# A change to a kernel

A Trainium2 kernel in raw Bass. Each change is traced through the code before it is run; then its result is given, and at the end why.

## The inputs

From the reference program:

~~~python
kernel_name = 'mk_adj_preln_d1_adj_256_38f0bc'
_drawn_inputs = setup_inputs
def setup_inputs(seed: int = 0):
    np.random.seed(seed)
    _w = jnp.asarray
    def _rec_inputs():
        import jax
        import jax.numpy as jnp
        _gk = jax.random.key(seed)
        x = -0.000929 + 1 * jax.random.normal(jax.random.fold_in(_gk, 1), (8192, 256), jnp.float32)
        _a = jax.random.bernoulli(jax.random.fold_in(_gk, 2), 0.000976562, (8192, 8192))
        _a = jnp.logical_or(_a, jnp.swapaxes(_a, -1, -2))
        _a = jnp.logical_or(_a, jnp.eye(8192, dtype=bool))
        adj = _a.astype(jnp.int32)
        return x, adj
    x, adj = _rec_inputs()
    def _L0_gnn_setup():
        import jax, jax.numpy as jnp
        import numpy as np
        HEADS = 4
        OUT_DIM = 64
        NEG_SLOPE = 0.2
        key = jax.random.key(seed)
        k1, k2, k3, k4 = jax.random.split(key, 4)
        n, in_dim = (4096, 256)
        x = jax.random.normal(k1, (n, in_dim), dtype=jnp.float32)
        adj = jax.random.randint(k2, (n, n), 0, 2, dtype=jnp.int32)
        W = jax.random.normal(k3, (in_dim, HEADS * OUT_DIM), dtype=jnp.float32) * 0.05
        att = jax.random.normal(k4, (HEADS, 2 * OUT_DIM), dtype=jnp.float32) * 0.05
        return {'x': x, 'adj': adj, 'W': W, 'att': att}
    _L0_gnn_all = _L0_gnn_setup()
    _L0_gnn_in = {k: v for k, v in _L0_gnn_all.items() if k in ('W', 'att', )}
    del _L0_gnn_all
    return {
        "x": x,
        "adj": adj,
        "L0_gnn_W": _L0_gnn_in["W"],
        "L0_gnn_att": _L0_gnn_in["att"],
    }
def setup_inputs(seed=0):
    import zlib
    import numpy as np
    out = dict(_drawn_inputs(seed))
    spreads = {}
    factors = {'L0_gnn_att': 3.781}
    for name, (base, spread) in spreads.items():
        noise = np.random.default_rng([zlib.crc32(name.encode()), seed]).standard_normal(out[name].shape)
        drawn = base * np.exp(spread * noise) if base else spread * noise
        out[name] = jnp.asarray(drawn.astype(out[name].dtype))
    for name, factor in factors.items():
        out[name] = (out[name] * factor).astype(out[name].dtype)
    return out
~~~

## The kernel

This version passes the check below. Parts that the changes do not touch are left out, as marked.

~~~python
import concourse.bass as bass
from concourse import mybir
from contextlib import ExitStack
def gat_kernel(nc: bass.Bass, x: bass.AP, adj: bass.AP, W: bass.AP, att: bass.AP, out: bass.AP):
    f32, f16, bf16 = mybir.dt.float32, mybir.dt.float16, mybir.dt.bfloat16
    f8, u8, u16, u32, i32 = (mybir.dt.float8e5, mybir.dt.uint8, mybir.dt.uint16, mybir.dt.uint32,
                             mybir.dt.int32)
    ALU, ACT, AX = mybir.AluOpType, mybir.ActivationFunctionType, mybir.AxisListType
    P = 128
    N, C = x.shape
    H = att.shape[0]
    D = att.shape[1] // 2
    KC = C // P
    WE = C + 2 * H
    PAIR = 2 * P
    NT = N // PAIR
    NR = N // P
    IT = 8
    F = IT * P
    NI = N // F
    G1 = D + 1
    GW = 2 * G1
    GP = 136
    DVE_CMP = (3, 5, 7)
    BT = 8
    NB = NT // BT
    SLOTT = 2
    NS = BT // SLOTT
    NC = 8
    NM = 4
    XB = SLOTT * 2 * 2 * GP * 2
    METAW = SLOTT * 3
    NPB = 4
    QR = 16
    TILE_AT = [t for t in range(3, NT) if t % 8 != 1]
    EARLY = len(TILE_AT)
    BEHIND = (NT - EARLY) // 2
    PKB = XB + 4 * METAW
    CT = 4
    NCH = NT // CT
    HUGE = 2.0 ** 80
    LEAST = 2.0 ** -40
    LEAK = 0.2
    EPS = 1e-5
    BITS = 0x78787878
    SIGNS = 0x80808080
    TWOS = 0x40404040
    pack = nc.dram_tensor("pack", [H, NS * NB, P, PKB], u8).ap()
    srow = nc.dram_tensor("srow", [H, N], f32).ap()
    x_t = x.rearrange("(t p b) c -> p t b c", p=P, b=2)
    out_t = out.rearrange("(t p b) c -> p t b c", p=P, b=2)
    adj_t = adj.rearrange("(t p b) j -> p t b j", p=P, b=2)
    ctx = ExitStack()
    with ctx:
        def sb(name, shape, dt):
            return ctx.enter_context(nc.sbuf_tensor(name, shape, dt))
        def sem(name):
            return ctx.enter_context(nc.semaphore(name))
        adjT = sb("adjT", [P, 2, NT, 2 * F], u8)
        raw = sb("raw", [P, 2, IT, PAIR], i32)
        nat = sb("nat", [P, 2, IT, PAIR], u8)
        wslot = sb("wslot", [P, NS, PKB], u8)
        plus = sb("plus", [P, NC, 2 * F], u8)
        minus = sb("minus", [P, NM, 2 * F], u8)
        srep = sb("srep", [P, 2, F], f32)
        bias = sb("bias", [P, H, NR], f32)
        hbias = sb("hbias", [P, 2, NR], f32)
# ... lines 68 to 71 left out
        coef = sb("coef", [P, NI * H + 1, IT, 2], f32)
# ... lines 73 to 77 left out
        scr = plus[:, :, :].rearrange("p a b -> p (a b)").bitcast(f32)
# ... lines 79 to 88 left out
        meta = osc[:, KC * WE:KC * WE + H * 16 * METAW].rearrange("p (h s w) -> p h s w", h=H, w=METAW)
        stats = osc[:, 1168:1168 + 6 * NR].rearrange("p (r s) -> p r s", s=6)
        mean, var, nmr, tmp, std, rstd = (osc[:, 1552 + NR * k:1552 + NR * (k + 1)] for k in range(6))
        asc = accs[:, :, :].rearrange("p a b -> p (a b)")
        sd = asc[:, 0:2 * H * NR].rearrange("p (k r) -> p k r", k=2 * H)
        vv = asc[:, 512:1024].rearrange("p (m h r) -> p m h r", m=2, h=H)
        gg = asc[:, 1024:1536].rearrange("p (m h r) -> p m h r", m=2, h=H)
        pw = asc[:, 1536:1792]
        pat = asc[:, 1792:1856]
        pat_b = pat.bitcast(f8)
        den = [w.bitcast(f16).rearrange("p (m h r) -> p m h r", m=2, h=H) for w in (asc[:, 768:1024], pw)]
        rawb = raw[:, :, :, :].rearrange("p s i j -> p (s i j)").bitcast(u8)
        packs = [wslot[:, 0:2, :], wslot[:, 2:4, :]] + [
            bytes_.rearrange("p (k b) -> p k b", k=2) for bytes_ in (
                minus[:, :, :].rearrange("p a b -> p (a b)")[:, 912 * 4:912 * 4 + 2 * PKB],
                rawb[:, IT * PAIR * 4:IT * PAIR * 4 + 2 * PKB])]
        assert NPB == len(packs) and KC * WE + H * 16 * METAW <= 912
        cmax, dmax, negd, neg2d, cg, wn2, wnorm = (small[:, 4 * k:4 * k + 4] for k in range(7))
        eps = small[:, 28:29]
        warm = small[:, 29:30]
        acc = ctx.enter_context(nc.psum_tensor("acc", [P, 6, 512], f32))
        tp = ctx.enter_context(nc.psum_tensor("tp", [P, 2, F], bf16))
        def group(m, r):
            return acc[:, 3 * m + r // 3, (r % 3) * GP:(r % 3) * GP + GW]
        def rows_in(bank):
            return range(3 * (bank % 3), min(3 * (bank % 3) + 3, IT))
        w_ld, att_ld = sem("w_ld"), sem("att_ld")
        x_ld = [sem(f"x_ld{k}") for k in range(4)]
        raw_ld = [sem(f"raw_ld{k}") for k in range(2)]
        const_rdy, wext_rdy = sem("const_rdy"), sem("wext_rdy")
        norm_rdy, nmax_rdy, nsq_rdy = sem("norm_rdy"), sem("nmax_rdy"), sem("nsq_rdy")
        stats_rdy, var_rdy, std_rdy, rstd_rdy = sem("stats_rdy"), sem("var_rdy"), sem("std_rdy"), sem("rstd_rdy")
        hn_rdy = sem("hn_rdy")
        hT_ps = sem("hT_ps")
        hT_rdy = sem("hT_rdy")
        h_ps = sem("h_ps")
        h_rdy = sem("h_rdy")
        sd_rdy = sem("sd_rdy")
        nat_rdy = sem("nat_rdy")
        tp_rdy = sem("tp_rdy")
        adjT_rdy = sem("adjT_rdy")
        turned = [sem("turned0"), sem("turned1")]
        dseq = sem("dseq")
        dmax_rdy, D_rdy, nD_rdy = sem("dmax_rdy"), sem("D_rdy"), sem("nD_rdy")
        v_rdy, ex_rdy, coef_rdy, g_rdy = sem("v_rdy"), sem("ex_rdy"), sem("coef_rdy"), sem("g_rdy")
        sT_ps, sT_rdy, sT_st = sem("sT_ps"), sem("sT_rdy"), sem("sT_st")
        x32_rdy = sem("x32_rdy")
        hi_rdy = sem("hi_rdy")
        lo_rdy, lo_ps, lom_rdy = sem("lo_rdy"), sem("lo_ps"), sem("lom_rdy")
        nident_rdy = sem("nident_rdy")
        meta_cp = sem("meta_cp")
        pk_st = [sem(f"pk_st{k}") for k in range(NPB)]
        w_slot = [sem(f"w_slot{k}") for k in range(NS)]
        s_ld = [sem("s_ld0"), sem("s_ld1")]
        bias_rdy, hb_rdy = sem("bias_rdy"), [sem("hb_rdy0"), sem("hb_rdy1")]
        cmp_act, cmp_dve = sem("cmp_act"), sem("cmp_dve")
        plus_rdy, masks_rdy = sem("plus_rdy"), sem("masks_rdy")
        steps = sem("steps")
# ... lines 147 to 150 left out
        fin, pseq, x_ok = sem("fin"), sem("pseq"), [sem("x_ok0"), sem("x_ok1")]
        x_in, o_st, gate = sem("x_in"), sem("o_st"), sem("gate")
        def weights_of(s, m):
            return packs[s][:, :, 0:XB].bitcast(f16).rearrange("p k (r m g) -> p k r m g", m=2, g=GP)[:, :, :, m, :]
        def lows(s):
            return acc[:, 2 * (s % 2):2 * (s % 2) + 2, 0:CT * D]
        block = ctx.enter_context(nc.Block())
        def hold(eng, s, v):
            eng.wait_ge(s, v)
            eng.sem_inc(gate, 1)
        def chunk(c4, s):
            return c4 // (NCH // NPB), (c4 % (NCH // NPB)) * (2 * NPB) + 2 * s
        def blocks(eng, body):
            with eng.Fori(0, NI - 1) as ib:
                heads(eng, ib, *body(ib))
            last_block(eng, *body(NI - 1))
        def last_block(eng, at_head, at_body):
            for k in range(H):
                g = (NI - 1) * H + k
                at_head(g, k % 2)
                if k == 0:
                    for tb in range(NB):
                        at_body(k % 2, g, tb, tb == 0, tb < BEHIND)
                else:
                    at_body(k % 2, g, 0, True, False)
                    with eng.Fori(1, NB) as tb:
                        at_body(k % 2, g, tb, False, False)
        def heads(eng, ib, at_head, at_body):
            with eng.Fori(0, H // 2) as hp:
                for odd in range(2):
                    g = ib * H + hp * 2 + odd
                    at_head(g, odd)
                    at_body(odd, g, 0, True)
                    with eng.Fori(1, NB) as tb:
                        at_body(odd, g, tb, False)
        @block.sync
        def _(sp):
# ... lines 188 to 193 left out
            def load_tile(j, s):
                for b in range(2):
                    sp.dma_start(raw[:, s, :, :].rearrange("p (t b) j -> p t b j", b=2)[:, :, b, :],
                                 adj_t[:, bass.ds((j // NT) * (IT // 2), IT // 2), b,
                                       bass.ds((j % NT) * PAIR, PAIR)]
                                 ).then_inc(raw_ld[s], 16)
            def load_raw(m2, s):
                load_tile(m2 * 2 + s, s)
            with sp.Fori(0, EARLY // 2) as m2:
                for s in range(2):
                    sp.wait_ge(nat_rdy, m2 * 2 + (s + 1))
                    load_raw(m2, s)
            sp.wait_ge(nat_rdy, EARLY + 1)
            load_tile(EARLY, 0)
            sp.wait_ge(sT_rdy, 1)
            sp.dma_start(srow.rearrange("h (r q) -> r h q", q=P),
                         sTs[0:NR, :].rearrange("r (h q) -> r h q", h=H)).then_inc(sT_st, 16)
            sp.wait_ge(sT_st, 16)
            sp.dma_start(srep[:, 0, :], srow[0, 0:F].partition_broadcast(P)).then_inc(s_ld[0], 16)
            def store_pack(c4, s):
                hold(sp, hi_rdy, c4 * (2 * NPB) + (2 * s + 10))
                hold(sp, lo_rdy, c4 * NPB + (s + 5))
                hold(sp, lom_rdy, c4 * NPB + (s + 3))
                hold(sp, meta_cp, c4 * (3 * NPB) + (3 * s + 3))
                h, first_slot = chunk(c4, s)
                sp.dma_start(pack[h, bass.ds(first_slot, 2), :, :].rearrange("k p b -> p k b"),
                             packs[s]).then_inc(pk_st[s], 16)
            with sp.Fori(0, H * NCH // NPB - 1) as c4:
                for s in range(NPB):
                    store_pack(c4, s)
            for s in range(NPB):
                store_pack(H * NCH // NPB - 1, s)
                if s > 0 and s < 3:
                    sp.wait_ge(pk_st[s - 1], 16 * (H * NCH // NPB + 1))
                    for k in range(2 * s - 2, 2 * s):
                        sp.dma_start(wslot[:, k, :], pack[0, k, :, :]).then_inc(w_slot[k], 16)
            sp.wait_ge(pk_st[3], 16 * (H * NCH // NPB + 1))
            load_tile(EARLY + 1, 1)
            def body(ib):
                def at_head(g, odd):
                    nxt = (g + 1) % (NI * H)
                    hold(sp, steps, g * NT + NC)
                    sp.dma_start(srep[:, 1 - odd, :],
                                 srow[nxt % H, bass.ds((nxt // H) * F, F)].partition_broadcast(P)
                                 ).then_inc(s_ld[1 - odd], 16)
                def at_body(odd, g, tb, first, prep=True):
                    n = g * NB + tb
                    def more(s):
                        if prep:
                            hold(sp, nat_rdy, n * 2 + (EARLY + s + 3))
                            hold(sp, plus_rdy, n * BT + 1)
                            m2 = n + EARLY // 2
                            sp.dma_start_transpose(
                                adjT[:, (m2 // (NT // 2)) % 2, (m2 % (NT // 2)) * 2 + s, :].bitcast(u16).rearrange(
                                    "p (i r) -> p i r", i=IT),
                                nat[:, s, :, :].rearrange("p i j -> p (i j)").bitcast(u16)).then_inc(turned[s], 16)
                            if not (isinstance(n, int) and n + EARLY // 2 + 1 == NI * NT // 2):
                                load_raw(n + (EARLY // 2 + 1), s)
                    def refill(s):
                        nxt = n + 1
                        hold(sp, steps, n * BT + (SLOTT * (s + 1) + NC))
                        sp.dma_start(wslot[:, s, :], pack[(nxt // NB) % H, (nxt % NB) * NS + s, :, :]
                                     ).then_inc(w_slot[s], 16)
# ... lines 257 to 261 left out
                    refill(3)
                return at_head, at_body
            blocks(sp, body)
            for s in range(NS):
                sp.wait_ge(w_slot[s], 16 * (NI * H * NB + 1))
            for s in range(2):
                sp.wait_ge(raw_ld[s], 32 * (NI * NT // 2))
                sp.wait_ge(turned[s], 16 * ((NI * NT - EARLY) // 2 + 1))
            sp.wait_ge(s_ld[0], 16 * (NI * H // 2 + 1))
        @block.gpsimd
        def _(pool):
            pool.memset(ident[:, :], 0.0).then_inc(pseq, 1)
            pool.memset(identb[:, :], 0.0).then_inc(pseq, 1)
            pool.memset(ones, 1.0).then_inc(const_rdy, 1)
            pool.memset(wslot[:, :, :].rearrange("p s b -> p (s b)").bitcast(u32), 0).then_inc(const_rdy, 1)
            pool.memset(coef[:, 0, :, :], 1.0).then_inc(const_rdy, 1)
            for a, b in ((912, 1168), (1936, 2048)):
                pool.memset(osc[:, a:b], 0.0).then_inc(const_rdy, 1)
            pool.wait_ge(pseq, 2)
            pool.affine_select(out=ident[:, :], in_=ident[:, :], compare_op=ALU.not_equal, fill=1.0, base=0,
                               pattern=[[-1, P]], channel_multiplier=1).then_inc(const_rdy, 1)
            pool.affine_select(out=identb[:, :], in_=identb[:, :], compare_op=ALU.not_equal, fill=1.0, base=0,
                               pattern=[[-1, P]], channel_multiplier=1).then_inc(const_rdy, 1)
            pool.wait_ge(dmax_rdy, 1)
            pool.partition_all_reduce(dmax, cmax, P, bass.bass_isa.ReduceOp.max).then_inc(D_rdy, 1)
            pool.wait_ge(g_rdy, 1)
            gg1 = gg.rearrange("p m h r -> p (m h r)")
            den1 = [t.rearrange("p m h r -> p (m h r)") for t in den]
            hs = meta.rearrange("p h s w -> p (h s) w")
            dd = vv[:, 0, :, :].rearrange("p h (s w) -> p (h s) w", w=2 * SLOTT)
            pool.tensor_copy(den1[0], gg1).then_inc(pseq, 1)
            pool.tensor_scalar(hs[:, :, 0:2 * SLOTT], dd, -1.0, None, ALU.mult).then_inc(pseq, 1)
            pool.tensor_copy(hs[:, :, 2 * SLOTT:METAW].bitcast(u16).rearrange("p s (k c) -> p s k c", c=2),
                             pat.bitcast(u16).rearrange("p (s k) -> p s k", k=SLOTT).unsqueeze(3)
                             .broadcast_to([P, H * NS * NB, SLOTT, 2])).then_inc(pseq, 1)
            pool.wait_ge(pseq, 5)
            pool.tensor_tensor(den1[1], gg1, den1[0], ALU.subtract).then_inc(pseq, 1)
            pool.wait_ge(pseq, 6)
            pool.wait_ge(nat_rdy, EARLY + 2)
            with pool.Fori(0, H * NCH // NPB) as c4:
                for s in range(NPB):
                    h, first_slot = chunk(c4, s)
                    hold(pool, pk_st[s], c4 * 16 + 16)
                    pool.tensor_copy(packs[s][:, :, XB:PKB].bitcast(u32),
                                     meta[:, h, bass.ds(first_slot, 2), :].bitcast(u32)).then_inc(meta_cp, 1)
                    for part in range(2):
                        pool.tensor_copy(
                            packs[s][:, :, 0:XB].bitcast(f16).rearrange(
                                "p k (r m g) -> p k r m g", m=2, g=GP)[:, :, :, :, part * G1 + D],
                            den[part][:, :, h, bass.ds(first_slot * (2 * SLOTT), 2 * CT)].rearrange(
                                "p m (k r) -> p k r m", k=2)).then_inc(meta_cp, 1)
            pool.tensor_scalar(bias[:, :, :].rearrange("p h (s w) -> p (h s) w", w=2 * SLOTT), dd, HUGE, None,
                               ALU.mult).then_inc(bias_rdy, 1)
            pool.wait_ge(bias_rdy, 1)
            for buf in range(2):
                pool.tensor_copy(hbias[:, buf, :], bias[:, buf, :]).then_inc(hb_rdy[buf], 1)
            pool.wait_ge(meta_cp, 3 * H * NCH)
            pool.wait_ge(hb_rdy[1], 1)
            pool.wait_ge(x32_rdy, H * NCH)
            pool.memset(accs[:, :, :], 1.0).then_inc(out_rdy, 6)
            cf = coef[:, 1:, :, 0]
            pool.wait_ge(coef_rdy, 1)
            pool.tensor_scalar(cf, cf, 2.0 ** -12, None, ALU.mult).then_inc(coef_rdy, 1)
            def rows_of(t, g, b):
                return t[:, bass.ds((g // H) * (IT // 2), IT // 2), b, bass.ds((g % H) * D, D)]
            def load_x(g, buf):
                for b in range(2):
                    pool.dma_start(osb[:, buf, b::2, :], rows_of(x_t, g, b)).then_inc(x_in, 16)
            def store_out(g, buf):
                for b in range(2):
                    pool.dma_start(rows_of(out_t, g, b), osb[:, buf, b::2, :]).then_inc(o_st, 16)
            def head_bias(g, buf):
                pool.tensor_copy(hbias[:, buf, :], bias[:, g % H, :]).then_inc(hb_rdy[buf], 1)
            pool.memset(osb[:, 1, :, :], 0.0).then_inc(x_ok[1], 1)
            load_x(0, 0)
# ... lines 337 to 352 left out
            for g in range(NI * H - 2, NI * H):
                pool.wait_ge(fin, g + 2)
                store_out(g, g % 2)
            pool.wait_ge(o_st, NI * H * 32)
        @block.scalar
        def _(act):
            def deviations(k):
                act.wait_ge(var_rdy, k + 1)
                rows = slice(QR * k, QR * (k + 1))
                act.activation(std[:, rows], var[:, rows], ACT.Sqrt).then_inc(std_rdy, 1)
            def normalise(r):
                if r % QR == 0:
                    act.wait_ge(rstd_rdy, r // QR + 1)
                act.wait_ge(hT_ps, r + 1)
                act.activation(hn[:, r % 2, :], hsb[:, r, :], ACT.Relu, bias=nmr[:, r:r + 1],
                               scale=rstd[:, r:r + 1]).then_inc(hn_rdy, 1)
            def store_h(r):
                act.wait_ge(h_ps, r + 3)
                act.activation(hsb[:, r, :], acc[:, 2 + r % 4, 0:C], ACT.Copy).then_inc(h_rdy, 1)
            def store_T(j):
                act.wait_ge(tp_rdy, j + 3)
                act.activation(adjT[:, 0, j, :].bitcast(bf16), tp[:, j % 2, :], ACT.Copy).then_inc(adjT_rdy, 1)
            deviations(0)
            for r in range(2):
                normalise(r)
            for t in range(NT):
                if t == QR // 2 - 2:
                    act.wait_ge(nmax_rdy, 1)
                    act.activation(wnorm, wn2, ACT.Sqrt, scale=float(C)).then_inc(nsq_rdy, 1)
                if t % (QR // 2) == 6 and t < NT - QR // 2:
                    deviations(t // (QR // 2) + 1)
# ... lines 384 to 388 left out
                act.activation(sd[:, :, 2 * t:2 * t + 2], acc[:, bank:bank + 2, C:WE].rearrange("p b k -> p k b"),
                               ACT.Copy).then_inc(sd_rdy, 1)
                if t - 1 in TILE_AT:
                    store_T(TILE_AT.index(t - 1))
# ... lines 393 to 395 left out
            for h in range(H):
                act.activation(vv[:, 0, h, :], sd[:, H + h, :], ACT.Exp, bias=negd[:, h:h + 1]).then_inc(v_rdy, 1)
                act.activation(vv[:, 1, h, :], sd[:, H + h, :], ACT.Exp, bias=neg2d[:, h:h + 1],
                               scale=LEAK).then_inc(v_rdy, 1)
            act.wait_ge(ex_rdy, 2)
            cf = coef[:, 1:, :, :].rearrange("p g r m -> p (g r m)")
            act.activation(cf, cf, ACT.Exp).then_inc(coef_rdy, 1)
            with act.Fori(0, H * NCH // NPB) as c4:
                for s in range(NPB):
                    act.wait_ge(pk_st[s], c4 * 16 + 16)
                    act.wait_ge(x32_rdy, c4 * NPB + (s + 1))
                    for m in (1, 0):
                        act.activation(weights_of(s, m)[:, :, :, 0:D],
                                       x32[:, s, m, :, :].rearrange("p (k r) g -> p k r g", k=2),
                                       ACT.Copy).then_inc(hi_rdy, 1)
                    act.wait_ge(lo_ps, c4 * NPB + (s + 5))
                    act.activation(weights_of(s, 1)[:, :, :, G1:G1 + D],
                                   lows(s).rearrange("p k (r g) -> p k r g", g=D),
                                   ACT.Copy, scale=-1.0).then_inc(lom_rdy, 1)
            def at_head(g, odd):
                hold(act, s_ld[odd], (g // 2) * 16 + 16)
                hold(act, hb_rdy[odd], g // 2 + 1)
            def at_body(odd, g, tb, sums=False):
                n = g * NB + tb
                for tt in range(BT):
# ... lines 421 to 423 left out
                    for b in range(2):
                        if b == 0 or tt not in DVE_CMP:
                            ins = act.activation(cm[:, :, b].bitcast(mybir.dt.int8), srep[:, odd, :],
                                                 ACT.Identity, bias=hbias[:, odd, r + b:r + b + 1],
                                                 scale=HUGE)
                    ins.then_inc(cmp_act, 1)
                    if sums and tt == 4:
                        sums_out(g)
            def to_next(g, odd):
                for tb in range(1, NB):
                    at_body(odd, g, tb)
                at_head(g + 1, 1 - odd)
                at_body(1 - odd, g + 1, 0, True)
            def sums_out(g):
                act.wait_ge(num_rdy, g + 1)
                for k in range(6):
                    if k < 5:
                        act.wait_ge(bank_done, g * (5 * NB) + (k + 1))
                    else:
                        act.wait_ge(steps, g * NT + NC)
                    first_row = IT * (k // 3) + rows_in(k)[0]
                    m = len(rows_in(k))
                    act.activation(accs[:, first_row:first_row + m, :],
                                   acc[:, k, 0:m * GP].rearrange("p (a g) -> p a g", a=m)[:, :, 0:GW],
                                   ACT.Copy).then_inc(out_rdy, 1)
            act.wait_ge(lo_rdy, H * NCH + NPB)
            at_head(0, 0)
# ... lines 451 to 459 left out
        def _(dve):
            own = [0]
            def link(ins):
                own[0] += 1
                ins.then_inc(dseq, 1)
                dve.wait_ge(dseq, own[0])
# ... lines 466 to 470 left out
            for k in range(KC):
                wk = wext[:, k, 0:C].rearrange("p (h d) -> p h d", h=H)
                link(dve.tensor_tensor(wt4, wk.unsqueeze(2).broadcast_to([P, H, 2, D]), at4, ALU.mult))
                ins = dve.tensor_reduce(wext[:, k, C:WE].rearrange("p (s h) -> p h s", s=2), wt4, AX.X, ALU.add)
                ins.then_inc(wext_rdy, 1)
                dve.wait_ge(wext_rdy, k + 1)
            dve.tensor_tensor(wsq, wext[:, :, 0:C], wext[:, :, 0:C], ALU.mult).then_inc(wext_rdy, 1)
            def row_stats(r):
                dve.bn_stats(stats[:, r, :], hsb[:, r, :]).then_inc(stats_rdy, 1)
            def variances(k):
                dve.wait_ge(stats_rdy, QR * (k + 1))
                rows = slice(QR * k, QR * (k + 1))
                me, ve, mo, vo = (stats[:, rows, c] for c in (1, 2, 4, 5))
                mn, v, t = mean[:, rows], var[:, rows], tmp[:, rows]
                dve.tensor_tensor(mn, me, mo, ALU.add)
                link(dve.tensor_tensor(t, me, mo, ALU.subtract))
                link(dve.tensor_tensor(t, t, t, ALU.mult))
                link(dve.tensor_tensor(v, ve, vo, ALU.add))
                link(dve.scalar_tensor_tensor(out=v, in0=t, scalar=C / 4.0, in1=v, op0=ALU.mult, op1=ALU.add))
                dve.tensor_scalar(v, v, 1.0 / C, EPS, ALU.mult, ALU.add).then_inc(var_rdy, 1)
            def reciprocals(k):
                dve.wait_ge(var_rdy, k + 1)
                dve.wait_ge(std_rdy, k + 1)
                rows = slice(QR * k, QR * (k + 1))
                mn, v, t, q = mean[:, rows], var[:, rows], tmp[:, rows], rstd[:, rows]
                link(dve.reciprocal(q, std[:, rows]))
                link(dve.tensor_tensor(t, q, q, ALU.mult))
                link(dve.tensor_tensor(t, t, v, ALU.mult))
                link(dve.tensor_scalar(t, t, -0.5, 1.5, ALU.mult, ALU.add))
                link(dve.tensor_tensor(q, q, t, ALU.mult))
                dve.scalar_tensor_tensor(out=nmr[:, rows], in0=mn, scalar=-0.5, in1=q, op0=ALU.mult,
                                         op1=ALU.mult).then_inc(rstd_rdy, 1)
            dve.wait_ge(x_ld[0], 16)
            for r in range(QR):
                row_stats(r)
            variances(0)
            reciprocals(0)
            dve.wait_ge(norm_rdy, 1)
            dve.tensor_reduce(wn2, acc[:, 5, 0:C].rearrange("p (h d) -> p h d", h=H), AX.X,
                              ALU.max).then_inc(nmax_rdy, 1)
            def convert(j, s, half):
                if half == 0:
                    dve.wait_ge(raw_ld[s], (j // 2 + 1) * 32)
                    dve.wait_ge(tp_rdy, j + 1)
                rows = slice(half * IT // 2, (half + 1) * IT // 2)
                ins = dve.tensor_scalar(nat[:, s, rows, :], raw[:, s, rows, :], 0.0, float(0xF8), ALU.is_gt, ALU.mult)
                if half == 1:
                    ins.then_inc(nat_rdy, 1)
            def convert_next(n, s):
                dve.wait_ge(raw_ld[s], n * 32 + (EARLY // 2 + 1) * 32)
                dve.wait_ge(turned[s], n * 16 + 16)
                dve.tensor_scalar(nat[:, s, :, :], raw[:, s, :, :], 0.0, float(0xF8), ALU.is_gt,
                                  ALU.mult).then_inc(nat_rdy, 1)
            def copy_hT(r, b):
                dve.wait_ge(hT_ps, r + 3)
                dve.wait_ge(h_ps, r + 1)
                dve.tensor_copy(hnT[:, b, :], acc[:, b, 0:C]).then_inc(hT_rdy, 1)
            for t in range(NT):
                k, u = t // (QR // 2) + 1, t % (QR // 2)
                more = list(range(QR * k + 3 * u, QR * k + min(3 * u + 3, QR))) if k < NR // QR else []
                if more and u == 0:
                    dve.wait_ge(x_ld[k], 16)
                for b in range(2):
                    copy_hT(2 * t + b, b)
                    if t in TILE_AT:
                        convert(TILE_AT.index(t), TILE_AT.index(t) % 2, b)
                    for r in more[b::2]:
                        row_stats(r)
                if k < NR // QR and u == 5:
                    variances(k)
                if k < NR // QR and u == 6:
                    reciprocals(k)
                if t == QR // 2:
                    dve.wait_ge(nsq_rdy, 1)
                    link(dve.tensor_scalar(cg, wnorm, 1.0, None, ALU.max))
                    link(dve.reciprocal(cg, cg))
            dve.wait_ge(sd_rdy, NT + 2)
            dve.tensor_reduce(cmax, sd[:, H:2 * H, :], AX.X, ALU.max).then_inc(dmax_rdy, 1)
            dve.wait_ge(sT_ps, 1)
            dve.tensor_scalar(sTs[0:NR, :].bitcast(u32), acc[0:NR, 4, 0:H * P].bitcast(u32), 1, 1,
                              ALU.logical_shift_right, ALU.logical_shift_left).then_inc(sT_rdy, 1)
            dve.tensor_scalar(ident[:, :], ident[:, :], -1.0, None, ALU.mult).then_inc(nident_rdy, 1)
            dve.wait_ge(D_rdy, 1)
            dve.tensor_scalar(negd, dmax, -1.0, None, ALU.mult).then_inc(nD_rdy, 1)
            dve.tensor_scalar(neg2d, dmax, -LEAK, None, ALU.mult).then_inc(nD_rdy, 1)
            def scaled_rows(c4, s):
                h, first_slot = chunk(c4, s)
                dve.wait_ge(hi_rdy, c4 * (2 * NPB) + (2 * s + 2))
                dve.wait_ge(lo_rdy, c4 * NPB + (s + 1))
                dve.wait_ge(lo_ps, c4 * NPB + (s + 1))
                r = first_slot * (2 * SLOTT)
                dve.tensor_tensor(
                    x32[:, s, :, :, :],
                    hsb[:, bass.ds(r, 2 * CT), bass.ds(h * D, D)].unsqueeze(1)
                    .broadcast_to([P, 2, 2 * CT, D]),
                    gg[:, :, h, bass.ds(r, 2 * CT)].unsqueeze(3).broadcast_to([P, 2, 2 * CT, D]),
                    ALU.mult).then_inc(x32_rdy, 1)
            cf = coef[:, 1:, :, :]
            for h in range(H):
                ins = dve.tensor_scalar(cf[:, h::H, :, 0], sd[:, h, :].rearrange("p (i r) -> p i r", r=IT),
                                        dmax[:, h:h + 1], 1.0 - LEAK, ALU.add, ALU.mult)
            link(ins)
            dve.tensor_scalar(cf[:, :, :, 1], cf[:, :, :, 0], -1.0, 0.0, ALU.mult, ALU.min).then_inc(ex_rdy, 1)
            dve.wait_ge(ex_rdy, 1)
            dve.tensor_scalar(cf[:, :, :, 0], cf[:, :, :, 0], 0.0, None, ALU.min).then_inc(ex_rdy, 1)
            for h in range(H):
                dve.wait_ge(v_rdy, 2 * h + 2)
                dve.tensor_scalar(gg[:, 0, h, :], vv[:, 0, h, :], cg[:, h:h + 1], 2.0 ** 27, ALU.mult, ALU.mult)
                dve.tensor_scalar(gg[:, 1, h, :], vv[:, 1, h, :], cg[:, h:h + 1], 2.0 ** 15, ALU.mult, ALU.mult)
            v0 = vv[:, 0, :, :].rearrange("p h r -> p (h r)")
            link(dve.tensor_scalar(pat_b, v0, 2.0 ** -28, 2.0 ** 15, ALU.max, ALU.mult, saturate=False))
            link(dve.tensor_scalar(pat.bitcast(u32), pat.bitcast(u32), BITS, None, ALU.bitwise_and))
            link(dve.tensor_copy(pw, pat_b))
            link(dve.tensor_scalar(pw.bitcast(u32), pw.bitcast(u32), 0x7F800000, None, ALU.bitwise_xor))
            g0 = gg[:, 0, :, :].rearrange("p h r -> p (h r)")
            link(dve.tensor_tensor(g0, g0, pw, ALU.mult))
            dve.wait_ge(h_rdy, NR + 4)
            dve.wait_ge(const_rdy, 7)
            dve.wait_ge(sT_st, 16)
            scaled_rows(0, 0)
            scaled_rows(0, 1)
            dd = sd[:, H:2 * H, :].rearrange("p h (s w) -> p (h s) w", w=2 * SLOTT)
            mag = vv[:, 0, :, :].rearrange("p h (s w) -> p (h s) w", w=2 * SLOTT)
            sgn = pw.rearrange("p (s w) -> p s w", w=2 * SLOTT)
            dve.tensor_scalar(sgn.bitcast(u32), dd.bitcast(u32), 31, 31, ALU.logical_shift_right,
                              ALU.logical_shift_left)
            link(dve.tensor_scalar(mag.bitcast(u32), dd.bitcast(u32), 0x7FFFFFFF, None, ALU.bitwise_and))
            link(dve.tensor_scalar(mag, mag, LEAST, None, ALU.max))
            link(dve.scalar_tensor_tensor(out=mag.bitcast(u32), in0=mag.bitcast(u32), scalar=1,
                                          in1=sgn.bitcast(u32), op0=ALU.bitwise_or, op1=ALU.bitwise_or))
            dve.tensor_scalar(pat.bitcast(u32), pat.bitcast(u32), SIGNS, None, ALU.bitwise_or).then_inc(g_rdy, 1)
            w4 = 2 * SLOTT
            def low_parts(c4, s):
                dve.wait_ge(x32_rdy, c4 * NPB + (s + 1))
                dve.wait_ge(hi_rdy, c4 * (2 * NPB) + (2 * s + 10))
                parts = weights_of(s, 0)
                dve.tensor_tensor(parts[:, :, :, G1:G1 + D],
                                  x32[:, s, 0, :, :].rearrange("p (k r) g -> p k r g", k=2),
                                  parts[:, :, :, 0:D], ALU.subtract).then_inc(lo_rdy, 1)
            def pack_four(c4, last):
                for s in range(NPB):
                    if s < 2:
                        scaled_rows(c4, s + 2)
                    elif not last:
                        scaled_rows(c4 + 1, s - 2)
                    low_parts(c4, s)
# ... lines 617 to 619 left out
            def body(ib):
                def at_body(odd, g, tb, first, prep=True):
                    n = g * NB + tb
                    def compare(tt):
                        s = tt // SLOTT
                        j = 2 * (tt % SLOTT) + 1
                        dve.wait_ge(w_slot[s], n * 16 + 16)
                        dve.wait_ge(steps, n * BT + (tt + 1))
                        dve.tensor_scalar(plus[:, tt % NC, :].rearrange("p (f b) -> p f b", b=2)[:, :, 1],
                                          srep[:, odd, :], wslot[:, s, XB:PKB].bitcast(f32)[:, j:j + 1],
                                          float(0x7F), ALU.is_le, ALU.add).then_inc(cmp_dve, 1)
                    def plus_mask(tt):
                        s = tt // SLOTT
# ... lines 633 to 636 left out
                        if tt in DVE_CMP:
                            dve.wait_ge(cmp_dve, n * len(DVE_CMP) + (DVE_CMP.index(tt) + 1))
                        masked = plus[:, tt % NC, :].bitcast(u32)
                        dve.scalar_tensor_tensor(out=masked, in0=masked,
                                                 scalar=wslot[:, s, XB:PKB].bitcast(u32)[:, j:j + 1],
                                                 in1=adjT[:, ib % 2, tb * BT + tt, :].bitcast(u32),
                                                 op0=ALU.bitwise_and, op1=ALU.bitwise_and).then_inc(plus_rdy, 1)
                    def minus_mask(tt):
                        dve.wait_ge(plus_rdy, n * BT + (tt + 1))
                        dve.wait_ge(steps, n * BT + (tt + 1 + NC - NM))
                        dve.tensor_scalar(minus[:, tt % NM, :].bitcast(u32), plus[:, tt % NC, :].bitcast(u32),
                                          1, TWOS, ALU.logical_shift_right, ALU.bitwise_and).then_inc(masks_rdy, 1)
# ... lines 649 to 672 left out
                def at_head(g, odd):
                    hold(dve, s_ld[odd], (g // 2) * 16 + 16)
                return at_head, at_body
            pm = accs[:, :, 0:G1].rearrange("p (m r) g -> p r m g", m=2)
            def epilogue(g, odd, step):
                if step == 0:
                    dve.wait_ge(out_rdy, g * 6 + 6)
                    dve.tensor_tensor(accs[:, :, 0:G1], accs[:, :, 0:G1], accs[:, :, G1:GW],
                                      ALU.add).then_inc(added, 1)
                if step == 1:
                    dve.wait_ge(added, g + 1)
                    mp = accs[:, :, 0:G1].rearrange("p (m r) g -> p m r g", m=2)
                    dve.tensor_tensor(mp, mp, coef[:, g, :, :].rearrange("p r m -> p m r").unsqueeze(3)
                                      .broadcast_to([P, 2, IT, G1]), ALU.mult).then_inc(scaled, 1)
                if step == 2:
                    dve.wait_ge(scaled, g + 1)
                    dve.tensor_tensor(pm[:, :, 0, :], pm[:, :, 0, :], pm[:, :, 1, :], ALU.add).then_inc(joined, 1)
                if step == 3:
                    dve.wait_ge(joined, g + 1)
                    dve.reciprocal(rden[:, :], pm[:, :, 0, D]).then_inc(rden_rdy, 1)
                if step == 4:
                    dve.wait_ge(rden_rdy, g + 1)
                    dve.tensor_tensor(num[:, :, :], pm[:, :, 0, 0:D],
                                      rden[:, :].unsqueeze(2).broadcast_to([P, IT, D]),
                                      ALU.mult).then_inc(num_rdy, 1)
                if step == 5:
                    dve.wait_ge(num_rdy, g + 2)
                    dve.wait_ge(x_ok[1 - odd], g // 2 + 1)
                    head = osb[:, 1 - odd, :, :]
                    dve.tensor_tensor(head, head, num[:, :, :], ALU.add).then_inc(fin, 1)
            dve.wait_ge(adjT_rdy, EARLY + 2)
            dve.wait_ge(coef_rdy, 2)
            dve.wait_ge(pk_st[2], 16 * (H * NCH // NPB + 1))
            blocks(dve, body)
            for step in range(6):
                epilogue(NI * H, 0, step)
        @block.tensor
        def _(pe):
            for s in (hT_ps, h_ps, tp_rdy):
# ... lines 712 to 728 left out
            for k in range(KC):
                ins = pe.matmul(acc[:, 5, 0:C], ones, wsq[:, k, :], start=(k == 0), stop=(k == KC - 1))
            ins.then_inc(norm_rdy, 1)
            def transpose_adj(j, slot, bank):
                pe.wait_ge(nat_rdy, j + 3)
                pe.wait_ge(adjT_rdy, j + 1)
                for i in range(IT):
                    ins = pe.transpose(tp[:, bank, i * P:(i + 1) * P], nat[:, slot, i, :].bitcast(bf16), identb[:, :])
                ins.then_inc(tp_rdy, 1)
            def transpose_row(r, b):
                pe.wait_ge(hn_rdy, r + 1)
                pe.wait_ge(hT_rdy, r + 1)
                for k in range(KC):
                    ins = pe.transpose(acc[:, b, k * P:(k + 1) * P], hn[:, b, k * P:(k + 1) * P], ident[:, :])
                ins.then_inc(hT_ps, 1)
            def project(t):
                r, u = 2 * t, t % 2
# ... lines 746 to 816 left out
def kernel(**inputs):
# ... lines 818 to 823 left out
    for name in ('x', 'adj', 'L0_gnn_W', 'L0_gnn_att'):
        a = _np.ascontiguousarray(inputs[name])
        arrays[f"in_{name}_dram"] = a
        args.append(nc.dram_tensor(f"in_{name}_dram", a.shape, _mybir.dt.from_np(a.dtype), kind="ExternalInput").ap())
    o = nc.dram_tensor("out_0_dram", inputs['x'].shape, _mybir.dt.float32, kind="ExternalOutput").ap()
# ... lines 829 to 832 left out
~~~

## The check

Each version is built for the chip and then run in the instruction-level simulator with its race detector on. The run must end, and the outputs must be finite and agree with the reference within bounds. A version can fail by a data race, a semaphore race, a deadlock, NaN or inf, wrong values, a read of memory that it has not written, or a refusal by the build. The simulator fills memory that was never written with NaN and refuses most reads of bytes that still belong to an earlier tile.

## Change 1, to the kernel above

~~~diff
--- before.py
+++ after.py
@@ -94,14 +94,18 @@
         vv = asc[:, 512:1024].rearrange("p (m h r) -> p m h r", m=2, h=H)
         gg = asc[:, 1024:1536].rearrange("p (m h r) -> p m h r", m=2, h=H)
         pw = asc[:, 1536:1792]
+        dsep, sgns = scr[:, 2048:2304], scr[:, 2304:2560]
         pat = asc[:, 1792:1856]
         pat_b = pat.bitcast(f8)
         den = [w.bitcast(f16).rearrange("p (m h r) -> p m h r", m=2, h=H) for w in (asc[:, 768:1024], pw)]
         rawb = raw[:, :, :, :].rearrange("p s i j -> p (s i j)").bitcast(u8)
-        packs = [wslot[:, 0:2, :], wslot[:, 2:4, :]] + [
-            bytes_.rearrange("p (k b) -> p k b", k=2) for bytes_ in (
-                minus[:, :, :].rearrange("p a b -> p (a b)")[:, 912 * 4:912 * 4 + 2 * PKB],
-                rawb[:, IT * PAIR * 4:IT * PAIR * 4 + 2 * PKB])]
+        early = [raw[:, 0, :, :], raw[:, 1, :, :], srep[:, :, :].rearrange("p a f -> p (a f)").bitcast(i32)
+                 .rearrange("p (i j) -> p i j", j=PAIR)]
+        packs = [wslot[:, 0:2, :],
+                 minus[:, :, :].rearrange("p a b -> p (a b)")[:, 912 * 4:912 * 4 + 2 * PKB]
+                 .rearrange("p (k b) -> p k b", k=2),
+                 wslot[:, 2:4, :],
+                 rawb[:, IT * PAIR * 4:IT * PAIR * 4 + 2 * PKB].rearrange("p (k b) -> p k b", k=2)]
         assert NPB == len(packs) and KC * WE + H * 16 * METAW <= 912
         cmax, dmax, negd, neg2d, cg, wn2, wnorm = (small[:, 4 * k:4 * k + 4] for k in range(7))
         eps = small[:, 28:29]
@@ -115,6 +119,8 @@
         w_ld, att_ld = sem("w_ld"), sem("att_ld")
         x_ld = [sem(f"x_ld{k}") for k in range(4)]
         raw_ld = [sem(f"raw_ld{k}") for k in range(2)]
+        a_ld = [[sem(f"a_ld{k}_{b}") for b in range(2)] for k in range(3)]
+        half_rdy = sem("half_rdy")
         const_rdy, wext_rdy = sem("const_rdy"), sem("wext_rdy")
         norm_rdy, nmax_rdy, nsq_rdy = sem("norm_rdy"), sem("nmax_rdy"), sem("nsq_rdy")
         stats_rdy, var_rdy, std_rdy, rstd_rdy = sem("stats_rdy"), sem("var_rdy"), sem("std_rdy"), sem("rstd_rdy")
@@ -130,6 +136,7 @@
         turned = [sem("turned0"), sem("turned1")]
         dseq = sem("dseq")
         dmax_rdy, D_rdy, nD_rdy = sem("dmax_rdy"), sem("D_rdy"), sem("nD_rdy")
+        mag_rdy, gg_rdy, den_rdy, meta_rdy = sem("mag_rdy"), sem("gg_rdy"), sem("den_rdy"), sem("meta_rdy")
         v_rdy, ex_rdy, coef_rdy, g_rdy = sem("v_rdy"), sem("ex_rdy"), sem("coef_rdy"), sem("g_rdy")
         sT_ps, sT_rdy, sT_st = sem("sT_ps"), sem("sT_rdy"), sem("sT_st")
         x32_rdy = sem("x32_rdy")
@@ -199,10 +206,12 @@
                                  ).then_inc(raw_ld[s], 16)
             def load_raw(m2, s):
                 load_tile(m2 * 2 + s, s)
-            with sp.Fori(0, EARLY // 2) as m2:
-                for s in range(2):
-                    sp.wait_ge(nat_rdy, m2 * 2 + (s + 1))
-                    load_raw(m2, s)
+            for j in range(EARLY):
+                for b in range(2):
+                    if j >= 3:
+                        sp.wait_ge((half_rdy, nat_rdy)[b], j - 2 + 2 * b)
+                    sp.dma_start(early[j % 3].rearrange("p (t b) j -> p t b j", b=2)[:, :, b, :],
+                                 adj_t[:, 0:IT // 2, b, j * PAIR:(j + 1) * PAIR]).then_inc(a_ld[j % 3][b], 16)
             sp.wait_ge(nat_rdy, EARLY + 1)
             load_tile(EARLY, 0)
             sp.wait_ge(sT_rdy, 1)
@@ -223,9 +232,11 @@
                     store_pack(c4, s)
             for s in range(NPB):
                 store_pack(H * NCH // NPB - 1, s)
-                if s > 0 and s < 3:
+                if s % 2 == 1:
                     sp.wait_ge(pk_st[s - 1], 16 * (H * NCH // NPB + 1))
-                    for k in range(2 * s - 2, 2 * s):
+                    if s == 3:
+                        sp.wait_ge(pk_st[1], 16 * (H * NCH // NPB + 1))
+                    for k in range(s - 1, s + 1):
                         sp.dma_start(wslot[:, k, :], pack[0, k, :, :]).then_inc(w_slot[k], 16)
             sp.wait_ge(pk_st[3], 16 * (H * NCH // NPB + 1))
             load_tile(EARLY + 1, 1)
@@ -265,7 +276,7 @@
             for s in range(NS):
                 sp.wait_ge(w_slot[s], 16 * (NI * H * NB + 1))
             for s in range(2):
-                sp.wait_ge(raw_ld[s], 32 * (NI * NT // 2))
+                sp.wait_ge(raw_ld[s], 32 * ((NI * NT - EARLY) // 2))
                 sp.wait_ge(turned[s], 16 * ((NI * NT - EARLY) // 2 + 1))
             sp.wait_ge(s_ld[0], 16 * (NI * H // 2 + 1))
         @block.gpsimd
@@ -284,19 +295,11 @@
                                pattern=[[-1, P]], channel_multiplier=1).then_inc(const_rdy, 1)
             pool.wait_ge(dmax_rdy, 1)
             pool.partition_all_reduce(dmax, cmax, P, bass.bass_isa.ReduceOp.max).then_inc(D_rdy, 1)
+            cf = coef[:, 1:, :, 0]
+            pool.wait_ge(coef_rdy, 1)
+            pool.tensor_scalar(cf, cf, 2.0 ** -12, None, ALU.mult).then_inc(coef_rdy, 1)
             pool.wait_ge(g_rdy, 1)
-            gg1 = gg.rearrange("p m h r -> p (m h r)")
-            den1 = [t.rearrange("p m h r -> p (m h r)") for t in den]
-            hs = meta.rearrange("p h s w -> p (h s) w")
-            dd = vv[:, 0, :, :].rearrange("p h (s w) -> p (h s) w", w=2 * SLOTT)
-            pool.tensor_copy(den1[0], gg1).then_inc(pseq, 1)
-            pool.tensor_scalar(hs[:, :, 0:2 * SLOTT], dd, -1.0, None, ALU.mult).then_inc(pseq, 1)
-            pool.tensor_copy(hs[:, :, 2 * SLOTT:METAW].bitcast(u16).rearrange("p s (k c) -> p s k c", c=2),
-                             pat.bitcast(u16).rearrange("p (s k) -> p s k", k=SLOTT).unsqueeze(3)
-                             .broadcast_to([P, H * NS * NB, SLOTT, 2])).then_inc(pseq, 1)
-            pool.wait_ge(pseq, 5)
-            pool.tensor_tensor(den1[1], gg1, den1[0], ALU.subtract).then_inc(pseq, 1)
-            pool.wait_ge(pseq, 6)
+            pool.wait_ge(meta_rdy, 2)
             pool.wait_ge(nat_rdy, EARLY + 2)
             with pool.Fori(0, H * NCH // NPB) as c4:
                 for s in range(NPB):
@@ -310,18 +313,10 @@
                                 "p k (r m g) -> p k r m g", m=2, g=GP)[:, :, :, :, part * G1 + D],
                             den[part][:, :, h, bass.ds(first_slot * (2 * SLOTT), 2 * CT)].rearrange(
                                 "p m (k r) -> p k r m", k=2)).then_inc(meta_cp, 1)
-            pool.tensor_scalar(bias[:, :, :].rearrange("p h (s w) -> p (h s) w", w=2 * SLOTT), dd, HUGE, None,
-                               ALU.mult).then_inc(bias_rdy, 1)
-            pool.wait_ge(bias_rdy, 1)
-            for buf in range(2):
-                pool.tensor_copy(hbias[:, buf, :], bias[:, buf, :]).then_inc(hb_rdy[buf], 1)
             pool.wait_ge(meta_cp, 3 * H * NCH)
-            pool.wait_ge(hb_rdy[1], 1)
             pool.wait_ge(x32_rdy, H * NCH)
             pool.memset(accs[:, :, :], 1.0).then_inc(out_rdy, 6)
-            cf = coef[:, 1:, :, 0]
-            pool.wait_ge(coef_rdy, 1)
-            pool.tensor_scalar(cf, cf, 2.0 ** -12, None, ALU.mult).then_inc(coef_rdy, 1)
+            pool.wait_ge(bias_rdy, 1)
             def rows_of(t, g, b):
                 return t[:, bass.ds((g // H) * (IT // 2), IT // 2), b, bass.ds((g % H) * D, D)]
             def load_x(g, buf):
@@ -400,6 +395,18 @@
             act.wait_ge(ex_rdy, 2)
             cf = coef[:, 1:, :, :].rearrange("p g r m -> p (g r m)")
             act.activation(cf, cf, ACT.Exp).then_inc(coef_rdy, 1)
+            act.wait_ge(mag_rdy, 1)
+            hs = meta.rearrange("p h s w -> p (h s) w")
+            act.activation(hs[:, :, 0:2 * SLOTT], dsep.rearrange("p (s w) -> p s w", w=2 * SLOTT), ACT.Copy,
+                           scale=-1.0).then_inc(meta_rdy, 1)
+            for buf in range(2):
+                act.activation(hbias[:, buf, :], dsep[:, buf * NR:(buf + 1) * NR], ACT.Copy,
+                               scale=HUGE).then_inc(hb_rdy[buf], 1)
+            act.activation(bias[:, :, :].rearrange("p h r -> p (h r)"), dsep, ACT.Copy,
+                           scale=HUGE).then_inc(bias_rdy, 1)
+            act.wait_ge(gg_rdy, 1)
+            act.activation(den[0].rearrange("p m h r -> p (m h r)"), gg.rearrange("p m h r -> p (m h r)"),
+                           ACT.Copy).then_inc(den_rdy, 1)
             with act.Fori(0, H * NCH // NPB) as c4:
                 for s in range(NPB):
                     act.wait_ge(pk_st[s], c4 * 16 + 16)
@@ -508,16 +515,14 @@
             dve.wait_ge(norm_rdy, 1)
             dve.tensor_reduce(wn2, acc[:, 5, 0:C].rearrange("p (h d) -> p h d", h=H), AX.X,
                               ALU.max).then_inc(nmax_rdy, 1)
-            def convert(j, s, half):
+            def convert(j, half):
+                dve.wait_ge(a_ld[j % 3][half], (j // 3 + 1) * 16)
                 if half == 0:
-                    dve.wait_ge(raw_ld[s], (j // 2 + 1) * 32)
                     dve.wait_ge(tp_rdy, j + 1)
-                rows = slice(half * IT // 2, (half + 1) * IT // 2)
-                ins = dve.tensor_scalar(nat[:, s, rows, :], raw[:, s, rows, :], 0.0, float(0xF8), ALU.is_gt, ALU.mult)
-                if half == 1:
-                    ins.then_inc(nat_rdy, 1)
+                dve.tensor_scalar(nat[:, j % 2, half::2, :], early[j % 3][:, half::2, :], 0.0, float(0xF8), ALU.is_gt,
+                                  ALU.mult).then_inc((half_rdy, nat_rdy)[half], 1)
             def convert_next(n, s):
-                dve.wait_ge(raw_ld[s], n * 32 + (EARLY // 2 + 1) * 32)
+                dve.wait_ge(raw_ld[s], n * 32 + 32)
                 dve.wait_ge(turned[s], n * 16 + 16)
                 dve.tensor_scalar(nat[:, s, :, :], raw[:, s, :, :], 0.0, float(0xF8), ALU.is_gt,
                                   ALU.mult).then_inc(nat_rdy, 1)
@@ -533,7 +538,7 @@
                 for b in range(2):
                     copy_hT(2 * t + b, b)
                     if t in TILE_AT:
-                        convert(TILE_AT.index(t), TILE_AT.index(t) % 2, b)
+                        convert(TILE_AT.index(t), b)
                     for r in more[b::2]:
                         row_stats(r)
                 if k < NR // QR and u == 5:
@@ -573,6 +578,13 @@
             dve.tensor_scalar(cf[:, :, :, 1], cf[:, :, :, 0], -1.0, 0.0, ALU.mult, ALU.min).then_inc(ex_rdy, 1)
             dve.wait_ge(ex_rdy, 1)
             dve.tensor_scalar(cf[:, :, :, 0], cf[:, :, :, 0], 0.0, None, ALU.min).then_inc(ex_rdy, 1)
+            dd = sd[:, H:2 * H, :].rearrange("p h r -> p (h r)")
+            dve.tensor_scalar(sgns.bitcast(u32), dd.bitcast(u32), 31, 31, ALU.logical_shift_right,
+                              ALU.logical_shift_left)
+            link(dve.tensor_scalar(dsep.bitcast(u32), dd.bitcast(u32), 0x7FFFFFFF, None, ALU.bitwise_and))
+            link(dve.tensor_scalar(dsep, dsep, LEAST, None, ALU.max))
+            dve.scalar_tensor_tensor(out=dsep.bitcast(u32), in0=dsep.bitcast(u32), scalar=1, in1=sgns.bitcast(u32),
+                                     op0=ALU.bitwise_or, op1=ALU.bitwise_or).then_inc(mag_rdy, 1)
             for h in range(H):
                 dve.wait_ge(v_rdy, 2 * h + 2)
                 dve.tensor_scalar(gg[:, 0, h, :], vv[:, 0, h, :], cg[:, h:h + 1], 2.0 ** 27, ALU.mult, ALU.mult)
@@ -583,22 +595,22 @@
             link(dve.tensor_copy(pw, pat_b))
             link(dve.tensor_scalar(pw.bitcast(u32), pw.bitcast(u32), 0x7F800000, None, ALU.bitwise_xor))
             g0 = gg[:, 0, :, :].rearrange("p h r -> p (h r)")
-            link(dve.tensor_tensor(g0, g0, pw, ALU.mult))
+            dve.tensor_tensor(g0, g0, pw, ALU.mult).then_inc(gg_rdy, 1)
+            dve.wait_ge(gg_rdy, 1)
             dve.wait_ge(h_rdy, NR + 4)
             dve.wait_ge(const_rdy, 7)
             dve.wait_ge(sT_st, 16)
             scaled_rows(0, 0)
+            link(dve.tensor_scalar(pat.bitcast(u32), pat.bitcast(u32), SIGNS, None, ALU.bitwise_or))
+            hs = meta.rearrange("p h s w -> p (h s) w")
+            dve.tensor_copy(hs[:, :, 2 * SLOTT:METAW].bitcast(u16).rearrange("p s (k c) -> p s k c", c=2),
+                            pat.bitcast(u16).rearrange("p (s k) -> p s k", k=SLOTT).unsqueeze(3)
+                            .broadcast_to([P, H * NS * NB, SLOTT, 2])).then_inc(meta_rdy, 1)
             scaled_rows(0, 1)
-            dd = sd[:, H:2 * H, :].rearrange("p h (s w) -> p (h s) w", w=2 * SLOTT)
-            mag = vv[:, 0, :, :].rearrange("p h (s w) -> p (h s) w", w=2 * SLOTT)
-            sgn = pw.rearrange("p (s w) -> p s w", w=2 * SLOTT)
-            dve.tensor_scalar(sgn.bitcast(u32), dd.bitcast(u32), 31, 31, ALU.logical_shift_right,
-                              ALU.logical_shift_left)
-            link(dve.tensor_scalar(mag.bitcast(u32), dd.bitcast(u32), 0x7FFFFFFF, None, ALU.bitwise_and))
-            link(dve.tensor_scalar(mag, mag, LEAST, None, ALU.max))
-            link(dve.scalar_tensor_tensor(out=mag.bitcast(u32), in0=mag.bitcast(u32), scalar=1,
-                                          in1=sgn.bitcast(u32), op0=ALU.bitwise_or, op1=ALU.bitwise_or))
-            dve.tensor_scalar(pat.bitcast(u32), pat.bitcast(u32), SIGNS, None, ALU.bitwise_or).then_inc(g_rdy, 1)
+            gg1, *den1 = (t.rearrange("p m h r -> p (m h r)") for t in (gg, *den))
+            dve.wait_ge(den_rdy, 1)
+            dve.tensor_tensor(den1[1], gg1, den1[0], ALU.subtract).then_inc(g_rdy, 1)
+            dve.wait_ge(bias_rdy, 1)
             w4 = 2 * SLOTT
             def low_parts(c4, s):
                 dve.wait_ge(x32_rdy, c4 * NPB + (s + 1))
@@ -702,7 +714,7 @@
                     dve.tensor_tensor(head, head, num[:, :, :], ALU.add).then_inc(fin, 1)
             dve.wait_ge(adjT_rdy, EARLY + 2)
             dve.wait_ge(coef_rdy, 2)
-            dve.wait_ge(pk_st[2], 16 * (H * NCH // NPB + 1))
+            dve.wait_ge(pk_st[1], 16 * (H * NCH // NPB + 1))
             blocks(dve, body)
             for step in range(6):
                 epilogue(NI * H, 0, step)
~~~

### Trace

1. Hunks in order.
 - Views: `dsep`, `sgns` = `scr[:, 2048:2304]`, `scr[:, 2304:2560]` (f32 words of `plus`); `early` = raw slot 0, raw slot 1, all of `srep`; `packs` reordered to wslot 0:2, minus, wslot 2:4, raw.
 - Semaphores: `a_ld[3][2]`, `half_rdy`, `mag_rdy`, `gg_rdy`, `den_rdy`, `meta_rdy`.
 - sync: early loads unrolled over three buffers by halves; the wslot refill after packing moved; final `raw_ld` count lowered.
 - gpsimd: the coef scaling moved up; den, meta, bias and hbias work removed.
 - scalar: meta, hbias, bias and den[0] added after the coef Exp.
 - vector: `convert` by `half::2` rows; the sign work and the OR on pat moved; meta and den[1] added; final wait `pk_st[1]`.

2. Sizes. N=8192, C=256, H=4, D=64, NT=32, NR=64, IT=8, F=1024, NI=8, NB=4, NCH=8, NPB=4. TILE_AT is t in 3..31 without 9, 17, 25: 29-3=26, so EARLY=26 and BEHIND=3. XB=2·2·2·136·2=2176, METAW=6, PKB=2200. `plus` is 8·2048=16384 bytes = 4096 words, so scr 2048:2560 is in range. `srep` is 2·1024 f32 = 2048 i32 = IT·PAIR=8·256. It fits.

3. Early load ring. Tile j goes to buffer j%3; half b covers rows i = t*2+b, that is `b::2`, four rows. `convert(j, half)` reads `early[j % 3][:, half::2, :]`, the same rows. Reload at j≥3 half 0 waits `half_rdy >= j-2`: half 0 of j-3 is increment number j-2. Half 1 waits `nat_rdy >= j`. If `nat_rdy` starts at 0, tile j-3 is reached at j-2; the PE waits `nat_rdy, j + 3` for tile j, so a base of 2 exists and tile j-3 gives j. The old load of m2=0, s=0 waited `nat_rdy 1`, and `load_tile(EARLY,0)` waits EARLY+1.
 Who makes the base of 2? The line `pe.wait_ge(nat_rdy, j + 3)` for j=0 needs tile 0 done, so the base is 2 if it means that tile. Old m2=0 s=1 waited 2, both preset. The old load of tile 2 waited 3, tile 0 done. Consistent.

4. load_tile(EARLY, 0) writes raw slot 0 after nat_rdy ≥ 27, meaning 25 tiles converted, j=0..24. Buffers: tile 24 is in 24%3=0, tile 25 in buffer 1 (raw slot 1). So slot 0's last reader, 24, is done. Good. `load_tile(EARLY + 1, 1)` comes after `pk_st[3]`, hence after packing; tile 25 is converted when Pool passes `nat_rdy, EARLY + 2` = 28. Good.
 Buffer 2, `srep`: last tile j=23 (23%3=2), done at nat_rdy 25 ≤ 27. The srep load follows the wait for 27. Good. Did anything else use `srep` early? Lines 68 to 71, 73 to 77 and 79 to 88 are left out, so aliases onto srep cannot be excluded there; the printed setup lines show none.

5. Semaphore counts. Each a_ld gets 16 per tile; convert waits (j//3+1)·16, and the next load to that semaphore waits for the conversion, so one DMA is in flight. `raw_ld`: load_tile gives 32 each; slot 0 gets tile 26 first, `convert_next` n=0 waits 32. Total late tiles 8·32-26=230, 115 per slot, final 32·115. Matches. For more(): `load_raw(n + 14)` writes tile 28+s; n=0. Fine, up to m2=127. The left-out lines 188 to 193 may hold initial loads; the old Fori started at tile 0, so tiles came only from it.

6. Do raw slots and x32 or packs alias? Pack 3 = rawb from byte 8192, raw slot 1 (8·256·4=8192), 4400 bytes. Its first writer is Pool's tensor_copy, after nat_rdy 28; or ACT's hi copy, after `x32_rdy`. ACT's hi write for s=3 waits x32_rdy≥4, on the DVE behind all converts in program order; the DVE increments on completion in order. Tile 25's convert reads raw slot 1, done before `copy` chains of links. Closed.

7. Pack order. s=1 is now minus bytes 3648..8048; `minus` is 4·2048=8192 bytes. osc appears to share minus words up to 912 by the assert `KC * WE + H * 16 * METAW <= 912`. But osc also holds stats 1168..1552, mean etc. 1552..1936, so those live in minus bytes 4672 up. These must be dead before pack 1 is written: ACT's s=1 hi write waits x32_rdy 2, after the normalise phases on ACT itself. Pool's meta copy to s=1 comes after `meta_rdy` 2 and `g_rdy`. The readers of nmr/rstd on ACT are covered by the DVE's waits on `h_rdy` and `v_rdy`, which come before its `x32_rdy` increments; the DVE's are waited. Previously the same region served s=2. Also Pool zeroes osc 912:1168 and 1936:2048 = pad regions; `const_rdy, 7` waited by DVE before scaled_rows. ACT hi follows that. Closed.

8. meta itself is osc words 528..912, minus bytes 2112..3648: below pack 1. Its new writers: ACT writes columns 0:4 after `mag_rdy`; DVE writes 4:6 after scaled_rows(0,0). meta's words previously: wext occupies 0:528? Any earlier user of osc 528:912 would lie in left-out views. `wsq`, wherever it lies, is read by the PE norm matmul, completed via norm_rdy, waited by DVE; closed for that. Pool reads meta after meta_rdy 2, which two engines increment once each; threshold is the total, so no ambiguity.

9. dsep/sgns in `plus` words 2048:2560, bytes 8192..10240. Which other views use scr? Lines 79 to 88 define them: candidates are hsb-less temporaries such as hn, hnT, x32, sTs, wext pieces. x32 holds [NPB,2,8,64] f32 = 4·1024 = 4096 words, larger than or equal to `plus` if placed there. Were x32 in scr, scaled_rows(0,0) writes words 0:1024, scaled_rows(0,1) 1024:2048, and (0,2) 2048:3072 exactly on dsep. The added `dve.wait_ge(bias_rdy, 1)` before pack_four, just before scaled_rows(c4, 2), guards precisely that: ACT's last read of dsep is the bias activation, which increments bias_rdy. The two hbias reads and the meta read precede it on ACT in strict order. Closed.

10. Could dsep collide with scr users live at mag time? The DVE writes sgns after ex_rdy work, following sd_rdy NT+2, sT_ps and sT_rdy. The projection phase is over by then: sd is complete, so hnT and hn were consumed by the PE. hn/hnT readers precede h_ps, and sd_rdy follows that. If `sTs` sat at words 2048.., the srow store could still read it; `dve.wait_ge(sT_st, 16)` was placed before scaled_rows(0, 0), so sTs plausibly lies in x32's area. sTs is H·P=512 f32 words for 64 partitions. The new writes at 2048:2560 come before that sT_st wait. Is sTs at 2048? The definition is left out (lines 79 to 88), so this cannot be settled. The old wait sat before scaled_rows(0,0), the first 1024 words, and before (0,1), which fits a place in 0:2048 but does not prove it. The raw early views do not enter.

11. accs aliases. sd = 0:512, vv = 512:1024, gg = 1024:1536, pw = 1536:1792, pat 1792:1856. den[0] is words 768:1024 = vv[:,1]; den[1] is pw. ACT writes den[0] after `gg_rdy`, when gg[1] (reading vv[:,1]) is done: gg[1] ops precede links and complete. g0 reads pw; den[1] write follows gg_rdy wait. pat_b reads v0 = vv[:,0]; fine. DVE: `den[1]` = gg1 - den[0] after `den_rdy`. Output f16 512 elements = 256 words. gg was scaled; same arithmetic as Pool's, gg f32 in1 f16. ACT Copy to f16 rounds as a cast; values beforehand went through Pool's copy.
 sgns work reads `dd`= sd, unchanged.

12. Moved pat. `link(pat |= SIGNS)` sits after scaled_rows(0,0), pw's read of pat_b linked before. meta copy waits through link. Then meta columns 4:6 as u16 pairs: the same expression as before.
 x32_rdy deadlock? ACT does meta, hbias, bias, waits gg_rdy, den. gg needs v_rdy, which ACT does earlier. mag_rdy is issued after ex_rdy 2, before v_rdy waits; ACT's Exp on cf waits ex_rdy 2 and D. DVE's scaled_rows(0,0) waits hi_rdy 2, lo_rdy 1, lo_ps 1, preset bases. No cycle. ACT's const_rdy for osc words irrelevant.

13. coef. Pool now waits coef_rdy 1 and scales before g_rdy; ACT's Exp increments coef_rdy. Pool's memset of out_rdy accs still waits meta_cp, x32_rdy H·NCH=32, bias_rdy. Readers of accs words: sd read by DVE dd before mag; gg by scaled_rows; den by Pool itself, meta_cp waited. ACT's den[0] precedes. DVE den[1] reads gg precede g_rdy. Fine. pat's DVE read: meta_rdy. Fine.
 head_bias on Pool later writes hbias[buf], hb_rdy one each from ACT first; Pool waits bias_rdy, after ACT's hb increments, so increment order holds. hbias buf 0 = head 0, dsep[0:64]·HUGE: dsep is h-major r, matching bias[:,0,:].

14. Refill. s=1: pk_st[0] final, load slots 0,1 (pack 0 bytes). pack[0,0..1] was written by chunk c4=0,s=0: first_slot 0, done. s=3: wait pk_st[2] (wslot 2:4 free) and pk_st[1]; loads slots 2,3 from pack[0,2..3], stored by chunk s=1, c4=0. pk_st[1] final covers it. hi_rdy etc for store are unaffected. The memset of `wslot` pads at const_rdy covers packs 0 and 2; osc 912:1168 and 1936:2048 covers pack 1 in part (words 912..2012). Its stats region is not zeroed but finite, and the padding is 136-130 columns; same bytes as old s=2. Raw pack: finite ints' bits.
 DVE's main-loop minus writes now wait `pk_st[1]`: pack 1's last store. plus writes: ACT compares into plus, x32 = scr; ACT waits lo_rdy final 36. Same guard as before, dsep dead. meta in minus: Pool's reads precede the last store by meta_cp. Closed.

15. DVE neighbours: gg[0] and gg[1] write, then v0/pat links; `link(pw xor)` before g0. g0 reads gg[0], several linked ops later. `sgns` and dsep: the sgns op is followed by link(and) and link(max), so done in order before the OR. cf min write to `ex_rdy` is separate memory. Pool's `load_x` and osb unaffected. Race of a_ld halves: distinct semaphores per half, closed.

16. Forecast: no fault shows. The riskiest new access is dsep in scr, closed against scaled_rows(0,2) by `dve.wait_ge(bias_rdy, 1)`; its remaining doubt is the unseen layout of scr, with sTs the candidate for a race. The raw/srep ring is closed by `half_rdy` and `nat_rdy`. A pass is expected.

Verdict before the run: it passes the check (chance of passing: 77 in 100).

### Result

The version failed with a data race.

~~~text
RaceCondition: Single-core race (core 0)
WRITE(minus) without proper synchronization with prior op READ(minus) which is Pool instruction #109, but this WRITE is only synchronized with Pool instructions through #108.
Prior Instruction I-1392 :  PL TensorCopy out=[dt.uint32@wslot_set+1644:[[2200, 128], [550, 2], [1, 6]]] in=[dt.uint32@minus_set:R[Pool_tmp_1401][[2048, 128], [1, 12]]]  update:S[meta_cp]++1
Current Instruction I-3608 : DVE TensorScalarPtr wait:S[steps]>=R[DVE_tmp_3605] out=[dt.uint32@minus_set+512:[[2048, 128], [1, 512]]] in=[dt.uint32@plus_set+512:[[4096, 128], [1, 512]], 1, 1077952576] op0=AluOpType.logical_shift_right reverse0=False op1=AluOpType.bitwise_and reverse1=False apply_transpose=False is_tensor_scalar_addr=False is_scalar_tensor_tensor=False is_tensor_tensor_scan=False negate_second_output=False  update:S[masks_rdy]++1
~~~

## Trying a fix

The DVE write covers minus bytes 2048 to 4096, `minus[:, 1, :]` in `minus_mask`. The Pool read is the `meta` copy, and meta occupies bytes 2112 to 3648. Its output at wslot word 1644 = 2·550 + 544 is the metadata of `packs[2]`. The reordering made the DVE's last wait `pk_st[1]`. That store's hold on `meta_cp` covers s=0 and s=1 of the last round only; the copies for s=2 and s=3 still read meta. Step 14 took that hold for all of them. Formerly `pk_st[2]` covered s=2, and Pool's `hb_rdy`, after its pack loop, likely ordered s=3 through ACT's compares; ACT now raises `hb_rdy` earlier. A repair must cover both readers, so returning to `pk_st[2]` alone is too little. Waiting for all of `meta_cp` on the DVE covers both and keeps the new order.

~~~diff
--- before.py
+++ after.py
@@ -716,4 +716,5 @@
             dve.wait_ge(coef_rdy, 2)
             dve.wait_ge(pk_st[1], 16 * (H * NCH // NPB + 1))
+            dve.wait_ge(meta_cp, 3 * H * NCH)
             blocks(dve, body)
             for step in range(6):
~~~

Pool raises `meta_cp` three times for each of 32 packs, 96 in all, and the wait asks for exactly 96, as Pool's own wait does. Every meta read then precedes the first minus write; `pk_st[1]` still guards pack 1. No cycle arises: Pool's last copies need only earlier stores, and the DVE has finished packing by then. The remaining risk is another access that relied on Pool's late `hb_rdy`, perhaps in left-out lines. Chance of passing: 85 in 100.

The patched version passed the check.

The run confirms the cure: the patched version passed, though it was not run on a chip. The reordered packs and earlier coef scaling stay. The last `meta` read is increment 94, so the wait for 96 also holds Vector for two `den` copies, which this race does not need. "ordered s=3 through ACT's compares" guesses at left-out lines: `dve.wait_ge(coef_rdy, 2)` already ordered every copy. The printed code shows no other place to mend.

## Why change 1 failed

In the passing kernel `dve.wait_ge(coef_rdy, 2)` covered every copy: Pool's coef scaling, the second increment of `coef_rdy`, followed the packing loop and `pool.wait_ge(meta_cp, 3 * H * NCH)`. Change 1 moved the scaling ahead of the loop. The rule is from the Trainium skill's architecture page: engines run independently and only semaphores order them. On a chip a late Pool copy could pack mask bits as thresholds; no chip was run.

The trace in hindsight. Step 14's "Pool's reads precede the last store by meta_cp" holds for pack 3's last store, not for pack 1's, the one Vector waits on, which reaches only 6 of the 12 copies in a trip. The same step's "Same guard as before" is about `plus` and Scalar's unchanged `lo_rdy` wait, and is true there. For `minus` the guard did change.

Step 13 saw Pool's coef scaling move and checked who increments `coef_rdy`, the readers of `accs` and the order of `hb_rdy`. It never asked what `coef_rdy` 2 had implied for its waiter. It also lists `bias_rdy` among the waits of the `accs` memset, but Pool's wait on it now follows the memset; this is harmless, since Vector passes `bias_rdy` before `x32_rdy` can reach 32.

Listing Vector's waits before `blocks(dve, body)` and what each now proves about Pool, then comparing `meta`'s bytes from step 8 with slot 1 of `minus`, shows the gap. The line that places `osc` in `minus` is left out, but step 7 infers it from the assert.

Step 4's "done at nat_rdy 25" for tile 23 should be 26, which is still within the wait for 27. Step 16's doubt over `sTs` was not the fault; the patched version keeps those lines and passes in the simulator.

To carry over. When an instruction that increments a semaphore is moved ahead of a loop or other work, list what each waiter had learned from it about that work, and check that the remaining waits still cover every read or write there that conflicts with what the waiter does next.
